# A change to a kernel

A Trainium2 kernel in raw Bass. Each change is traced through the code before it is run; then its result is given, and at the end why.

## The inputs

From the reference program:

~~~python
kernel_name = 'mk_xattn_seq_d1_seqx_r2_f32fa6'
~~~

The reference program's inputs, by name, type and shape:

~~~text
x: float32 [2, 2048, 640]
ctx_768: float32 [2, 128, 384]
L0_xattn_Wq: float32 [640, 640]
L0_xattn_Wk: float32 [384, 640]
L0_xattn_Wv: float32 [384, 640]
L0_xattn_Wq_ca: float32 [4, 640]
L0_xattn_Wk_ca: float32 [384, 640]
L0_xattn_Wv_ca: float32 [384, 640]
L0_xattn_Wout: float32 [640, 640]
L0_xattn_b_out: float32 [640]
~~~

## The kernel

This version passes the check below. Parts that the changes do not touch are left out, as marked.

~~~python
import numpy as np
import concourse.bass as bass
from concourse import mybir
from contextlib import ExitStack
F32, F32R = mybir.dt.float32, mybir.dt.float32r
ALU, ACT, AX = mybir.AluOpType, mybir.ActivationFunctionType, mybir.AxisListType
P = 128
B, S, H = 2, 2048, 640
NH, D = 8, 80
CAD = 384
NT = 4
NK = P - NT
SCALE = float(D) ** -0.5
TILES = S // P
KT = H // P
CT = CAD // P
SETS, R = 2, 4
BANK = 512
SLOTS = 32
HALF = H // 2
GROUPS = TILES // 2
G2 = 2 * P
YW = (NT - 1) * NH
YC = 2 * YW + 1
CW = 2 * NK + NH * NT
STRIDE = 1096
MMW = KT * STRIDE
QUADS = SETS * TILES
EW = R * CAD
E_BUFS, HI_BUFS, LO_BUFS = 3, 3, 2
UNITS = 2 * CT
UNITS_B = TILES * UNITS
V_BANK = (6, 2, 6)
OWN = 2
EARLY = 5
HERE = 3
LEFT = ({0: (0, 1), 1: (1,)}, {1: (2, 3), 2: (3,)})
RIGHT = ({2: (4,), 3: (4, 5)}, {3: (6,), 4: (6, 7)})
def head_pieces():
    return [[(h, max(h * D, j * P) - j * P, min((h + 1) * D, (j + 1) * P) - j * P) for h in range(NH)
             if h * D < (j + 1) * P and (h + 1) * D > j * P] for j in range(KT)]
def head_strips(pieces):
    before = [max([h * D - j * P for j in range(KT) for p in pieces[j] if p[0] == h] + [0]) for h in range(NH)]
    after = [max(P - D - (h * D - j * P) for j in range(KT) for p in pieces[j] if p[0] == h) for h in range(NH)]
    at = [before[0]]
    for h in range(1, NH):
        at.append(at[-1] + D + max(after[h - 1], before[h]))
    return at, at[-1] + D + max(after[NH - 1], 0)
def gather_pairs():
    index = np.linspace(0, CAD - 1, S).astype(np.int64)
    assert (index == (np.arange(S) * (CAD - 1)) // (S - 1)).all()
    return [(i, c) for i in range(TILES)
            for c in range(index[i * P] // P, index[i * P + P - 1] // P + 1)]
def y_left(k, j):
    return LEFT[k].get(j, ())
def y_right(k, j):
    return RIGHT[k].get(j, ())
def mm_at(j, k):
    if k == 0:
        return j * STRIDE, CW
    width = [3 * NK + YW * (len(y_left(a, j)) + len(y_right(a, j))) for a in range(2)]
    return j * STRIDE + CW + (width[0] if k == 2 else 0), width[k - 1]
def ps_at(j, k):
    return 0 if k == 0 else YW * (2 - len(y_left(k - 1, j)))
def s_at(j, h):
    k = 1 + h // 3 if h < 6 else 0
    at = mm_at(j, k)[0] + (YW * len(y_left(k - 1, j)) if k else 0)
    return at + (h % 3 if k else h - 6) * NK
def build(nc, x, ctx_in, wq, wk, wv, wqca, wkca, wvca, wout, bout, out):
# ... lines 70 to 76 left out
    with ctx:
        def sb(name, shape, dt=F32):
            return ctx.enter_context(nc.sbuf_tensor(name, shape, dt))
        def sem(name):
            return ctx.enter_context(nc.semaphore(name))
# ... lines 82 to 86 left out
        with nc.sbuf_tensor("wv_in", [P, 2, CT, H], F32) as wv_in:
            pass
        wo_hi = sb("wo_hi", [P, KT, H], F32R)
        with nc.sbuf_tensor("wo_in", [P, KT, H], F32) as wo_in:
            pass
        wo_lo = sb("wo_lo", [P, KT, H], F32R)
        v_tok = sb("v_tok", [P, B, H])
        vs_hi = sb("vs_hi", [P, strip_w], F32R)
        vs_lo = sb("vs_lo", [P, strip_w], F32R)
        with nc.sbuf_tensor("e_hi", [P, HI_BUFS, EW], F32R) as e_hi, nc.sbuf_tensor("vcab", [NH * NT, H], F32) as vcab:
            pass
        mm_hi = sb("mm_hi", [P, MMW], F32R)
        with (nc.sbuf_tensor("e_lo", [P, LO_BUFS, EW], F32R) as e_lo, nc.sbuf_tensor("e2nd", [P, EW], F32) as e2nd,
              nc.sbuf_tensor("ns0", [P, 2, CAD], F32) as ns0):
            pass
        mm_lo = sb("mm_lo", [P, MMW], F32R)
        xin = sb("xin", [P, 2, H])
        with nc.sbuf_tensor("kT", [P, NH, B * P], F32) as kT:
# ... lines 105 to 127 left out
        with (nc.sbuf_tensor("ctx_tok", [P, B, CAD], F32) as ctx_tok, nc.sbuf_tensor("ctxT", [P, CT, B, P], F32) as ctxT):
            pass
        with (nc.sbuf_tensor("ns1", [P, 2, CAD], F32) as ns1, nc.sbuf_tensor("p2T", [NH * NT, G2], F32) as p2T,
              nc.sbuf_tensor("e01", [P, 2, EW], F32) as e01):
            pass
        aTm = sb("aTm", [P, R, CAD], F32R)
        with (nc.sbuf_tensor("xT_used", [P, H], F32), nc.sbuf_tensor("tmp", [P, YW, NH, 2], F32) as tmp,
              nc.sbuf_tensor("tmp_rest", [P, H - 2 * NH * YW + H], F32), nc.sbuf_tensor("bias", [P, H], F32) as bias):
# ... lines 136 to 138 left out
        with nc.sbuf_tensor("wqT", [P, NH, H], F32) as wqT:
            with nc.sbuf_tensor("raw1", [P, KT * SETS, R, P], F32) as raw1:
                pass
            with (nc.sbuf_tensor("wk_in", [P, 2, CT, H], F32) as wk_in,
                  nc.sbuf_tensor("wq_in", [P, KT, H], F32) as wq_in, nc.sbuf_tensor("wqca_in", [NT, H], F32) as wqca_in,
                  nc.sbuf_tensor("v_ca", [B * NT, H], F32) as v_ca):
                pass
        with (nc.sbuf_tensor("pT_hi", [P, NH, G2], F32R) as pT_hi, nc.sbuf_tensor("pT_lo", [P, NH, G2], F32R) as pT_lo,
              nc.sbuf_tensor("oT_hi", [P, KT, G2], F32R) as oT_hi, nc.sbuf_tensor("oT_lo", [P, KT, G2], F32R) as oT_lo,
              nc.sbuf_tensor("res", [P, 2, H], F32) as res):
            pass
        gT = sb("gT", [P, SETS, S], F32R)
        ybuf = sb("ybuf", [P, TILES, 3 * NH // 2, YC], F32R)
        aTs = sb("aTs", [P, SETS, R, CAD], F32R)
        PS = ctx.enter_context(nc.psum_tensor("PS", [P, 8, BANK], F32))
        def flat(first, banks=2):
            return PS[:, first:first + banks, :].rearrange("p b n -> p (b n)")
        def slot(T, k):
            return (3 * T + k) % 4
        def s_ps(T, h):
            k = 1 + h // 3 if h < 6 else 0
            at = (2 * YW + h % 3 * NK) if k else (h - 6) * NK
            return PS[:, slot(T, k), at:at + NK]
        def g_ps(T):
            return PS[:, slot(T, 0), 2 * NK:CW].rearrange("p (h t) -> p h t", h=NH)
        def y_ps(T, k):
            at = slot(T, k) * BANK
            w = 2 * YW + 3 * NK
            return PS[:, :, :].rearrange("p b n -> p (b n)")[:, at:at + 2 * w].rearrange("p (a n) -> p a n", a=2)[:, :, 0:2 * YW]\
                .rearrange("p a (h d) -> p a h d", h=2)
        def y_to(i, k, lo):
            at = lo * (YW + 1)
            return ybuf[:, i].rearrange("p (a q t) d -> p q a t d", a=2, t=3)[:, k - 1, :, 1:3, at:at + YW]
        def y_of(i, h):
            m = h // 2
            rows = ybuf[:, i].rearrange("p k d -> p (k d)")
            return rows[:, (3 * m + 2) * YC:(3 * m + 3) * YC] if h % 2 else rows[:, 3 * m * YC:(3 * m + 2) * YC]
        def y_cols(h):
            return YC if h % 2 else 2 * YC
        def e_of(p):
            return e2nd[:, :] if p % E_BUFS == 2 else e01[:, p % E_BUFS, :]
        def sT_bank(p):
            return 3 * (p % 2)
        def mm_two(half, j, h):
            at, step = s_at(j, h), s_at(j, h + 1) - s_at(j, h)
            return half[:, at:at + 2 * step].rearrange("p (r k) -> p r k", r=2)[:, :, 0:NK]
        def mm_heads(half, j, k):
            at = s_at(j, (6, 0, 3)[k])
            n = 2 if k == 0 else 3
            return half[:, at:at + n * NK].rearrange("p (h k) -> p h k", h=n)
        def mm_g(half):
            return half[:, :].rearrange("p (j n) -> p j n", j=KT)[:, :, 2 * NK:CW]
        def y_runs(j):
            runs = []
            for k in range(2):
                at, w = mm_at(j, k + 1)
                if y_left(k, j):
                    runs.append((at, y_left(k, j)))
                if y_right(k, j):
                    runs.append((at + w - YW * len(y_right(k, j)), y_right(k, j)))
            return runs
        YRUNS = [(j, at, hs) for j in range(KT) for at, hs in y_runs(j)]
        def strip(half, j, h):
            at = strip_at[h] - (h * D - j * P)
            return half[:, at:at + P]
        def pT_ps_of(i):
            return flat((0, 2)[i]) if i < OWN else flat(4)
        def pT_rows(i):
            return NK if i < OWN else P
        def oT_bank(g, j):
            return (4, 0, 1, 6, 7)[j] if g == 0 else 6 + j % 2
        def out_bank(i):
            return 2 * (1 - i) if i < OWN else 2 * (i % 2)
        def ns_of(s):
            return (ns0, ns1)[s]
        raw_kept = nc.dram_tensor("raw_kept", (P, KT * NH, P), F32, kind="Internal").ap()
        ex_kept = nc.dram_tensor("ex_kept", (B, TILES, P, NH * P), F32, kind="Internal").ap()
# ... lines 216 to 229 left out
        sc_ps, neg_made, exp_made, yh_made, yl_made = sem("sc_ps"), sem("neg_made"), sem("exp_made"), sem("yh_made"), sem("yl_made")
# ... lines 231 to 236 left out
        aT_ps, aTa_made, aTd_made = sem("aT_ps"), sem("aTa_made"), sem("aTd_made")
        sT_ps, e_made, eha_made, ehd_made, elo_made, pv_done = (sem("sT_ps"), sem("e_made"), sem("eha_made"), sem("ehd_made"),
                                                                sem("elo_made"), sem("pv_done"))
        acc_done = sem("acc_done")
        nsa_made, nsd_made, nT_ps, rl_made, tmp_made, s2_made = (sem("nsa_made"), sem("nsd_made"), sem("nT_ps"), sem("rl_made"),
                                                                 sem("tmp_made"), sem("s2_made"))
        m2_made, s2d_made, e2_made, l2_made, r2_made, p2_made = (sem("m2_made"), sem("s2d_made"), sem("e2_made"), sem("l2_made"),
# ... lines 244 to 249 left out
        out_ps, xbias, res_made = sem("out_ps"), sem("xbias"), sem("res_made")
# ... lines 251 to 255 left out
        def _(sp):
            def load_x(b, i):
                sp.dma_start(xin[:, i % 2, :], x_rows[b * S + i * P:b * S + (i + 1) * P, :]).then_inc(x_in[i % 2], 16)
# ... lines 259 to 276 left out
            for b in range(B):
                for i in range(TILES):
                    T = b * TILES + i
# ... lines 280 to 292 left out
                def load_ex(i):
                    sp.dma_start(ex[:, i % 2].rearrange("p h k -> p (h k)"), ex_kept[b, i]).then_inc(ex_in[i % 2], 16)
# ... lines 295 to 300 left out
                for h in range(NH):
                    sp.dma_start(vcab[h * NT:(h + 1) * NT, h * D:(h + 1) * D], v_tok[NK:P, b, h * D:(h + 1) * D]).then_inc(vcab_in, 16)
                sp.wait_ge(pT_ps, b * TILES + 1)
                load_ex(2)
                sp.wait_ge(pv_done, (b + 1) * QUADS)
                sp.dma_start(bias[:, :], bout.partition_broadcast(P)).then_inc(bias_in, 16)
                sp.wait_ge(pT_ps, b * TILES + 2)
                load_ex(3)
                for i in range(TILES):
                    T = b * TILES + i
                    if i + 4 < TILES:
                        sp.wait_ge(pT_ps, T + 3)
                        load_ex(i + 4)
                    sp.wait_ge(res_made, T + 1)
                    sp.dma_start(out_rows[T * P:(T + 1) * P, :], res[:, i % 2, :]).then_inc(stored[i % 2], 16)
                    if i + 2 < TILES:
# ... lines 317 to 329 left out
        def _(pool):
# ... lines 331 to 355 left out
            def ones(shape, axes):
                view = one[:, 0:1]
                for a in range(axes):
                    view = view.unsqueeze(2)
                return view.broadcast_to(shape)
            def g_columns(b):
                nc.gpsimd.tensor_tensor(mm_g(mm_hi), wca[:, :, :, :].rearrange("p j h t -> p j (h t)"), ones([P, KT, NH * NT], 1),
                                        ALU.mult).then_inc(mmgh_made, 1)
                pool.wait_ge(mmgh_made, b + 1)
                nc.gpsimd.tensor_tensor(mm_g(mm_lo), wca[:, :, :, :].rearrange("p j h t -> p j (h t)"), mm_g(mm_hi).bitcast(F32),
                                        ALU.subtract).then_inc(mmy_made, 1)
# ... lines 367 to 383 left out
            def value_strips(b):
                for h in range(NH):
                    nc.gpsimd.tensor_tensor(vs_hi[:, strip_at[h]:strip_at[h] + D], v_tok[:, b, h * D:(h + 1) * D], ones([P, D], 0), ALU.mult)\
                        .then_inc(vsh_made, 1)
                for h in range(NH):
                    pool.wait_ge(vsh_made, b * NH + h + 1)
                    nc.gpsimd.tensor_tensor(vs_lo[:, strip_at[h]:strip_at[h] + D], v_tok[:, b, h * D:(h + 1) * D],
                                            vs_hi[:, strip_at[h]:strip_at[h] + D].bitcast(F32), ALU.subtract).then_inc(vsl_made, 1)
            def normalise(b, i):
                T = b * TILES + i
                pool.wait_ge(rinv_made, T + 1)
                nc.gpsimd.tensor_tensor(ex[:, i % 2, :, 0:NK], ex[:, i % 2, :, 0:NK],
                                        rinv[:, i % 2, :].unsqueeze(2).broadcast_to([P, NH, NK]), ALU.mult).then_inc(norm_made, 1)
# ... lines 397 to 412 left out
            for b in range(B):
# ... lines 414 to 435 left out
                def gathered(i):
                    T = b * TILES + i
                    pool.wait_ge(ex_in[i % 2], (b * GROUPS + i // 2 + 1) * 16)
                    pool.wait_ge(p2x_made, 2 * b + (1 if i < EARLY else 2))
                    nc.gpsimd.tensor_tensor(ex[:, i % 2, :, NK:P], p2x[:, i, :].rearrange("p (h t) -> p h t", h=NH), ones([P, NH, NT], 1),
                                            ALU.mult).then_inc(px_made, 1)
                def add_bias(i):
                    T = b * TILES + i
                    pool.wait_ge(x_in[i % 2], (b * TILES + GROUPS + i // 2 + 1) * 16)
                    nc.gpsimd.tensor_tensor(xin[:, i % 2, :], xin[:, i % 2, :], bias[:, :], ALU.add).then_inc(xbias, 1)
# ... lines 446 to 457 left out
        def _(act):
# ... lines 459 to 467 left out
            for b in range(B):
                def xT(i):
                    T = b * TILES + i
                    act.wait_ge(xT_ps, T + 1)
                    if i >= 2:
                        act.wait_ge(sc_ps, 3 * (T - 1))
                    nc.scalar.activation(xT_hi[:, i % 2].rearrange("p k n -> p (k n)"), flat(4)[:, 0:H], ACT.Copy).then_inc(xTh_made, 1)
                def exps(i, k):
                    T = b * TILES + i
# ... lines 477 to 492 left out
                def g(i):
                    T = b * TILES + i
                    act.wait_ge(gT_ps, T + 1)
                    nc.scalar.activation(gT[:, :, i * P:(i + 1) * P], PS[:, 5, P:P + SETS * P].rearrange("p (s n) -> p s n", s=SETS),
                                         ACT.Copy).then_inc(gT_made, 1)
                xT(0)
                if b:
                    for u in range(2):
                        act.wait_ge(stored[u], b * GROUPS * 16)
                xT(1)
                exps(0, 0)
                g(0)
                exps(0, 1)
                act.wait_ge(aTm_ps, b + 1)
                act.wait_ge(aTm_zero, b + 1)
                for r in range(R):
                    nc.scalar.activation(aTm[r * SLOTS:r * SLOTS + 16, r, :], PS[r * SLOTS:r * SLOTS + 16, 6, 0:CAD],
# ... lines 510 to 517 left out
                exps(TILES - 1, 2)
                act.wait_ge(aT_ps, 2 * b + 1)
                act.wait_ge(aTs_zero, 1)
                for r in (0, 2):
                    nc.scalar.activation(aTs[r * SLOTS:r * SLOTS + 18, 0, r, :], PS[r * SLOTS:r * SLOTS + 18, 6, 0:CAD], ACT.Copy)\
                        .then_inc(aTa_made, 1)
                def quad_exps(p):
                    N = b * QUADS + p
                    act.wait_ge(sT_ps, N + 1)
                    if p >= E_BUFS:
                        act.wait_ge(elo_made, N - E_BUFS + 1)
                    nc.scalar.activation(e_of(p), flat(sT_bank(p), 3), ACT.Exp, scale=SCALE).then_inc(e_made, 1)
                    if p % 2 == 0:
                        if p >= HI_BUFS:
                            act.wait_ge(pv_done, N - HI_BUFS + 1)
                        nc.scalar.activation(e_hi[:, p % HI_BUFS, :], flat(sT_bank(p), 3), ACT.Exp, scale=SCALE).then_inc(eha_made, 1)
                def take(s):
                    act.wait_ge(acc_done, b * SETS + s + 1)
                    nc.scalar.activation(ns_of(s)[0:2 * YC, 0, :], PS[0:2 * YC, 6, 0:CAD], ACT.Copy).then_inc(nsa_made, 1)
                for p in range(QUADS):
                    quad_exps(p)
                    if p == QUADS // 2 + 1:
                        take(0)
                def pT(i):
                    T, n = b * TILES + i, pT_rows(i)
                    act.wait_ge(pT_ps, T + 1)
                    if i >= 2:
                        act.wait_ge(oT_ps, (b * GROUPS + i // 2) * KT)
                    nc.scalar.activation(pT_hi[0:n, :, i % 2 * P:(i % 2 + 1) * P], pT_ps_of(i)[0:n].rearrange("p (h n) -> p h n", h=NH),
                                         ACT.Copy).then_inc(pTh_made, 1)
                def take_p2T():
                    act.wait_ge(p2x_ps, 2 * b + 1)
                    nc.scalar.activation(p2T[:, :], PS[0:NH * NT, 5, 0:G2], ACT.Copy).then_inc(p2T_made, 1)
                def take_p2x(n):
                    i0, i1, bank, at = ((OWN, EARLY, 5, G2), (EARLY, TILES, 7, 0))[n]
                    act.wait_ge(p2x_ps, 2 * b + n + 1)
                    nc.scalar.activation(p2x[:, i0:i1].rearrange("p i n -> p (i n)"), PS[:, bank, at:at + (i1 - i0) * 32], ACT.Copy)\
                        .then_inc(p2x_made, 1)
# ... lines 556 to 558 left out
                def oT(g):
                    if g:
                        act.wait_ge(out_ps, b * TILES + 2 * g)
                    for j in range(KT):
                        act.wait_ge(oT_ps, (b * GROUPS + g) * KT + j + 1)
                        nc.scalar.activation(oT_hi[:, j, :], PS[:, oT_bank(g, j), 0:G2], ACT.Copy).then_inc(oTh_made, 1)
                def soft2(n):
                    act.wait_ge(s2d_made, 2 * b + n + 1)
                    g0, g1 = ((0, NH), (NH, CT * NH))[n]
                    nc.scalar.activation(e2[:, g0:g1, :], e2[:, g0:g1, :], ACT.Exp, scale=-1.0).then_inc(e2_made, 1)
                def next_high(n):
                    j, k = n // 3, n % 3
                    nc.scalar.activation(mm_heads(mm_hi, j, k), mm_heads(mm_lo, j, k).bitcast(F32), ACT.Copy).then_inc(mmh_made, 1)
# ... lines 572 to 589 left out
        def _(dve):
# ... lines 591 to 615 left out
            for b in range(B):
                def xT(i):
                    T = b * TILES + i
                    dve.wait_ge(xTh_made, T + 1)
                    nc.vector.tensor_tensor(xT_lo[:, i % 2].rearrange("p k n -> p (k n)"), flat(4)[:, 0:H],
                                            xT_hi[:, i % 2].bitcast(F32).rearrange("p k n -> p (k n)"), ALU.subtract).then_inc(xTl_made, 1)
                def least(i, k):
                    T = b * TILES + i
                    dve.wait_ge(sc_ps, 3 * T + k + 1)
                    h0, h1 = ((6, 8), (0, 3), (3, 6))[k]
                    at = 2 * YW if k else 0
                    nc.vector.tensor_reduce(neg[:, i % 2, h0:h1], PS[:, slot(T, k), at:at + (h1 - h0) * NK].rearrange("p (h k) -> p h k", h=h1 - h0),
                                            AX.X, ALU.min).then_inc(neg_made, 1)
                def g_rep(T):
                    return g_ps(T).unsqueeze(2).broadcast_to([P, NH, 2, NT])
                def gs_half(i, lo):
                    return gs[:, i % 2, :, 8 * lo:8 * lo + 8].rearrange("p h (a t) -> p h a t", a=2)
                def g(i):
                    T = b * TILES + i
                    if T >= 2:
                        dve.wait_ge(gT_ps, T - 1)
                    nc.vector.tensor_copy(gs_half(i, 0).bitcast(F32R), g_rep(T)).then_inc(gsh_made, 1)
                    dve.wait_ge(gsh_made, T + 1)
                    nc.vector.tensor_tensor(gs_half(i, 1).bitcast(F32R), g_rep(T), gs_half(i, 0), ALU.subtract).then_inc(gs_made, 1)
                def y_low(i, k):
                    T = b * TILES + i
                    dve.wait_ge(exp_made, 3 * T + k + 1)
                    nc.vector.tensor_tensor(y_to(i, k, 1), y_ps(T, k), y_to(i, k, 0).bitcast(F32), ALU.subtract).then_inc(yl_made, 1)
                def inv(i):
                    T = b * TILES + i
                    dve.wait_ge(exp_made, 3 * T + 3)
                    if T >= 2:
                        dve.wait_ge(norm_made, T - 1)
                    nc.vector.reciprocal(rinv[:, i % 2, :], sums[:, i % 2, :]).then_inc(rinv_made, 1)
                def unit(i, n):
                    N = b * UNITS_B + i * UNITS + n
                    dve.wait_ge(mx_ps, N + 1)
                    nc.vector.tensor_reduce(mpart[:, n // 2, :, 2 * (n % 2):2 * (n % 2) + 2, i].rearrange("p s k -> p k s"),
                                            PS[:, 6 + N % 2, :].rearrange("p (k s n) -> p k s n", k=2, s=SETS), AX.X, ALU.max)\
                        .then_inc(mx_made, 1)
# ... lines 656 to 671 left out
                def as_half(c, lo):
                    return as_[:, c, :, 0:16].rearrange("p h (a l t) -> p h a l t", a=2, l=2)[:, :, :, lo, :]
                def ca(c):
                    return caT[:, c, b, :].unsqueeze(1).unsqueeze(1).broadcast_to([P, NH, 2, NT])
# ... lines 676 to 709 left out
                def as_max(t):
                    return as_[:, :, :, t].rearrange("p c h -> p (c h)")
# ... lines 712 to 718 left out
                for n, (s, r) in enumerate(((0, 1), (0, 3), (1, 0), (1, 1), (1, 2), (1, 3))):
                    if n % 2 == 0:
                        dve.wait_ge(aT_ps, 2 * b + s + 1)
                    nc.vector.tensor_copy(aTs[r * SLOTS:r * SLOTS + 18, s, r, :], PS[r * SLOTS:r * SLOTS + 18, 6 + s, 0:CAD]).then_inc(aTd_made, 1)
                inv(TILES - 1)
                def take(s):
                    dve.wait_ge(pv_done, b * QUADS + (s + 1) * TILES)
                    nc.vector.tensor_copy(ns_of(s)[0:2 * YC, 1, :], PS[0:2 * YC, 7, 0:CAD]).then_inc(nsd_made, 1)
                for p in range(QUADS):
                    N = b * QUADS + p
                    if p % 2:
                        dve.wait_ge(e_made, N + 1)
                        if p >= HI_BUFS:
                            dve.wait_ge(pv_done, N - HI_BUFS + 1)
                        nc.vector.tensor_copy(e_hi[:, p % HI_BUFS, :], e_of(p)).then_inc(ehd_made, 1)
                        dve.wait_ge(ehd_made, b * QUADS // 2 + p // 2 + 1)
                    else:
                        dve.wait_ge(eha_made, b * QUADS // 2 + p // 2 + 1)
                    if p >= LO_BUFS:
                        dve.wait_ge(pv_done, N - LO_BUFS + 1)
                    nc.vector.tensor_tensor(e_lo[:, p % LO_BUFS, :], e_of(p), e_hi[:, p % HI_BUFS, :].bitcast(F32), ALU.subtract)\
                        .then_inc(elo_made, 1)
                    if p == QUADS // 2:
                        take(0)
                take(1)
                def heads_sum(c):
                    ps = PS[:, 5 + c, 0:NH * YC].rearrange("p (h d) -> p h d", h=NH)
                    dve.wait_ge(nT_ps, CT * b + c + 1)
                    nc.vector.reciprocal(rl[:, c, :], ps[:, :, YW]).then_inc(rl_made, 1)
                    dve.wait_ge(rl_made, CT * b + c + 1)
                    for half in range(2):
                        last = nc.vector.tensor_tensor(tmp[:, :, :, half].rearrange("p d h -> p h d"), ps[:, :, half * (YW + 1):half * (YW + 1) + YW],
                                                       rl[:, c, :].unsqueeze(2).broadcast_to([P, NH, YW]), ALU.mult)
                    last.then_inc(tmp_made, 1)
                    dve.wait_ge(tmp_made, CT * b + c + 1)
                    nc.vector.tensor_reduce(s2[:, c * NH:(c + 1) * NH, 1:NT],
                                            tmp[:, :, :, :].rearrange("p (q t) h a -> p q t (h a)", t=NT - 1), AX.X, ALU.add).then_inc(s2_made, 1)
                def soft2(n):
                    g0, g1 = ((0, NH), (NH, CT * NH))[n]
                    dve.wait_ge(s2_made, CT * b + (1, CT)[n])
                    nc.vector.tensor_reduce(m2[:, g0:g1], s2[:, g0:g1, :], AX.X, ALU.min).then_inc(m2_made, 1)
                    dve.wait_ge(m2_made, 2 * b + n + 1)
                    nc.vector.tensor_tensor(e2[:, g0:g1, :], s2[:, g0:g1, :], m2[:, g0:g1].unsqueeze(2).broadcast_to([P, g1 - g0, NT]), ALU.subtract)\
                        .then_inc(s2d_made, 1)
                def probs2(n):
                    g0, g1 = ((0, NH), (NH, CT * NH))[n]
                    dve.wait_ge(e2_made, 2 * b + n + 1)
                    nc.vector.tensor_reduce(l2[:, g0:g1], e2[:, g0:g1, :], AX.X, ALU.add).then_inc(l2_made, 1)
                    dve.wait_ge(l2_made, 2 * b + n + 1)
                    nc.vector.reciprocal(r2[:, g0:g1], l2[:, g0:g1]).then_inc(r2_made, 1)
                    dve.wait_ge(r2_made, 2 * b + n + 1)
                    nc.vector.tensor_tensor(p2[:, :, :].rearrange("p c (h t) -> p (c h) t", t=NT)[:, g0:g1, :], e2[:, g0:g1, :],
                                            r2[:, g0:g1].unsqueeze(2).broadcast_to([P, g1 - g0, NT]), ALU.mult).then_inc(p2_made, 1)
                def pT(i):
                    T, n = b * TILES + i, pT_rows(i)
                    dve.wait_ge(pTh_made, T + 1)
                    nc.vector.tensor_tensor(pT_lo[0:n, :, i % 2 * P:(i % 2 + 1) * P], pT_ps_of(i)[0:n].rearrange("p (h n) -> p h n", h=NH),
                                            pT_hi[0:n, :, i % 2 * P:(i % 2 + 1) * P].bitcast(F32), ALU.subtract).then_inc(pTl_made, 1)
                def oT(g):
                    for j in range(KT):
                        dve.wait_ge(oTh_made, (b * GROUPS + g) * KT + j + 1)
                        nc.vector.tensor_tensor(oT_lo[:, j, :], PS[:, oT_bank(g, j), 0:G2], oT_hi[:, j, :].bitcast(F32), ALU.subtract)\
                            .then_inc(oTl_made, 1)
                def add_x(i):
                    T, u = b * TILES + i, i % 2
                    dve.wait_ge(out_ps, T + 1)
                    dve.wait_ge(xbias, T + 1)
                    if T >= 2:
                        dve.wait_ge(stored[u], (b * GROUPS + i // 2) * 16)
                    nc.vector.tensor_tensor(res[:, u, :].rearrange("p (f n) -> p f n", f=2), PS[:, out_bank(i):out_bank(i) + 2, 0:HALF],
                                            xin[:, u, :].rearrange("p (f n) -> p f n", f=2), ALU.add).then_inc(res_made, 1)
                def next_low(n):
                    j, k = n // 3, n % 3
                    dve.wait_ge(mmh_made, 4 * KT + n + 1)
                    nc.vector.tensor_tensor(mm_heads(mm_lo, j, k), mm_heads(mm_lo, j, k).bitcast(F32), mm_heads(mm_hi, j, k).bitcast(F32), ALU.subtract)\
                        .then_inc(mml_made, 1)
# ... lines 795 to 818 left out
        def _(pe):
# ... lines 820 to 864 left out
            for b in range(B):
                def xT(i):
                    T = b * TILES + i
                    pe.wait_ge(x_in[i % 2], (b * TILES + i // 2 + 1) * 16)
                    if i >= 2:
                        pe.wait_ge(gT_made, T - 1)
                    if i >= 1:
                        pe.wait_ge(xTl_made, T)
                    for j in range(KT):
                        last = nc.tensor.transpose(flat(4)[:, j * P:(j + 1) * P], xin[:, i % 2, j * P:(j + 1) * P], ident[:, :])
                    last.then_inc(xT_ps, 1)
                def g_stack(i):
                    T = b * TILES + i
                    if i + 1 < TILES:
                        pe.wait_ge(xTl_made, T + 2)
                    pe.wait_ge(gs_made, T + 1)
                    for s in range(SETS):
                        last = nc.tensor.transpose(PS[:, 5, P + s * P:P + (s + 1) * P],
                                                   gs[:, i % 2, s * R:(s + 1) * R, :].rearrange("p r n -> p (r n)"), ident[:, :])
                    last.then_inc(gT_ps, 1)
                def unit(i, n):
                    N = b * UNITS_B + i * UNITS + n
                    if n == 0:
                        pe.wait_ge(gT_made, b * TILES + i + 1)
                    if N >= 2:
                        pe.wait_ge(mx_made, N - 1)
                    c, r0 = n // 2, 2 * (n % 2)
                    for k in range(2):
                        last = mul(PS[:, 6 + N % 2, k * G2:(k + 1) * G2].rearrange("p (s n) -> p s n", s=SETS), aTm[:, r0 + k, c * P:(c + 1) * P],
                                   gT[:, :, i * P:(i + 1) * P], start=True, stop=True)
                    last.then_inc(mx_ps, 1)
                AT = (3, 12, 21, 35, 39, 43)
                def step(i):
                    T = b * TILES + i
# ... lines 899 to 968 left out
                                                   as_[:, c, s * R:(s + 1) * R, :].rearrange("p r n -> p (r n)"), ident[:, :])
                    last.then_inc(aT_ps, 1)
                def sT(p):
                    N = b * QUADS + p
                    s, kt = p // TILES, p % TILES
                    if p == 0:
                        pe.wait_ge(exp_made, 3 * (b + 1) * TILES - 2)
                        pe.wait_ge(yl_made, 2 * (b + 1) * TILES - 1)
                    elif p == 1:
                        pe.wait_ge(yl_made, 2 * (b + 1) * TILES)
                    elif p % 2 == 0:
                        pe.wait_ge(eha_made, b * QUADS // 2 + p // 2)
                    else:
                        pe.wait_ge(e_made, N - 1)
                    for r in range(R):
                        if p == 0 and r % 2:
                            pe.wait_ge(aTd_made, 6 * b + r // 2 + 1)
                        elif p == 0:
                            pe.wait_ge(aTa_made, 2 * b + r // 2 + 1)
                        if p == TILES:
                            pe.wait_ge(aTd_made, 6 * b + 3 + r)
                        at = r * CAD
                        while at < (r + 1) * CAD:
                            to = min((r + 1) * CAD, (at // BANK + 1) * BANK)
                            last = mul(flat(sT_bank(p), 3)[:, at:to], gT[:, s, kt * P:(kt + 1) * P], aTs[:, s, r, at - r * CAD:to - r * CAD],
                                       start=True, stop=True, skip_group_check=True)
                            at = to
                    last.then_inc(sT_ps, 1)
                def pv(p):
                    N = b * QUADS + p
                    s, kt = p // TILES, p % TILES
                    if p == 0:
                        pe.wait_ge(z_made, b + 1)
                        pe.wait_ge(aTa_made, 2 * (b + 1))
                        pe.wait_ge(aTd_made, 6 * (b + 1))
                        pe.wait_ge(mx_made, (b + 1) * UNITS_B)
                    if p % 2:
                        pe.wait_ge(ehd_made, b * QUADS // 2 + p // 2 + 1)
                    else:
                        pe.wait_ge(eha_made, b * QUADS // 2 + p // 2 + 1)
                    for r in range(R):
                        if kt == 0 and s == 1 and r == 0:
                            pe.wait_ge(nsa_made, SETS * b + 1)
                        if kt == 0 and s == 1 and r == 2:
                            pe.wait_ge(nsd_made, SETS * b + 1)
                        mul(PS[0:y_cols(r), 6 + r // 2, 0:CAD], y_of(kt, s * R + r), e_hi[:, p % HI_BUFS, r * CAD:(r + 1) * CAD],
                            start=(kt == 0 and r % 2 == 0), stop=False, skip_group_check=True)
                    pe.wait_ge(elo_made, N + 1)
                    for r in range(R):
                        last = mul(PS[0:y_cols(r), 6 + r // 2, 0:CAD], y_of(kt, s * R + r), e_lo[:, p % LO_BUFS, r * CAD:(r + 1) * CAD],
                                   start=False, stop=(kt == TILES - 1 and r % 2 == 1), skip_group_check=True)
                        if kt == TILES - 1 and r == 1:
                            last.then_inc(acc_done, 1)
                    last.then_inc(pv_done, 1)
                def nT(c):
                    for n in range(2 * SETS):
                        last = nc.tensor.transpose(PS[:, 5 + c, n * 2 * YC:(n + 1) * 2 * YC], ns_of(n // 2)[0:2 * YC, n % 2, c * P:(c + 1) * P],
                                                   ident[0:2 * YC, 0:2 * YC])
                    last.then_inc(nT_ps, 1)
                def gather(ns, n):
                    i0, bank, first = ((OWN, 5, G2), (EARLY, 7, 0))[n]
                    for m in ns:
                        i, c = pairs[m]
                        at = first + (i - i0) * 32
                        last = mul(PS[:, bank, at:at + 32], sel[:, m, :], p2[:, c, :], skip_group_check=True,
                                   start=(m == 0 or pairs[m - 1][0] != i), stop=(m + 1 == len(pairs) or pairs[m + 1][0] != i))
                    last.then_inc(p2x_ps, 1)
                def pT(i):
                    T, n = b * TILES + i, pT_rows(i)
                    if i < OWN:
                        pe.wait_ge(ex_in[i], (b * GROUPS + 1) * 16)
                        if i == 0:
                            pe.wait_ge(eha_made, (b + 1) * QUADS // 2)
                        else:
                            pe.wait_ge(e_made, (b + 1) * QUADS)
                    else:
                        pe.wait_ge(px_made, b * (TILES - OWN) + i - OWN + 1)
                        pe.wait_ge(pTl_made, T)
                    for h in range(NH):
                        last = nc.tensor.transpose(pT_ps_of(i)[0:n, h * P:(h + 1) * P], ex[:, i % 2, h, 0:n], ident[:, :])
                    last.then_inc(pT_ps, 1)
                sT(0)
                sT(1)
                for p in range(QUADS):
                    if p + 2 < QUADS:
                        sT(p + 2)
                    else:
                        pT(p + 2 - QUADS)
                    pv(p)
                pe.wait_ge(nsa_made, SETS * (b + 1))
                pe.wait_ge(nsd_made, SETS * (b + 1))
                nT(0)
                def own_heads():
# ... lines 1062 to 1080 left out
                    for j in range(KT):
                        mul(PS[:, oT_bank(0, j), 0:G2], vcab[:, j * P:(j + 1) * P], p2T[:, :], start=False, stop=True,
                            skip_group_check=True).then_inc(oT_ps, 1)
                def heads_T(g):
                    pe.wait_ge(pTl_made, b * TILES + 2 * g + 2)
# ... lines 1086 to 1096 left out
                def output(g, u):
                    T = b * TILES + 2 * g + u
                    if g:
                        pe.wait_ge(res_made, T if g == 1 and u == 0 else T - 1)
                    else:
                        pe.wait_ge(oTl_made, (b * GROUPS) * KT + (1, KT)[u])
                    for j in range(KT):
                        pe.wait_ge(oTl_made, (b * GROUPS + g) * KT + j + 1)
                        if g + 1 == GROUPS and u and j + 1 == KT and b + 1 < B:
                            next_xT()
                        for n, (l, rr) in enumerate(((oT_hi, wo_hi), (oT_hi, wo_lo), (oT_lo, wo_hi))):
                            for f in range(2):
                                last = mul(PS[:, out_bank(2 * g + u) + f, 0:HALF], l[:, j, u * P:(u + 1) * P], rr[:, j, f * HALF:(f + 1) * HALF],
                                           start=(j == 0 and n == 0), stop=(j == KT - 1 and n == 2))
                    last.then_inc(out_ps, 1)
                def next_xT():
                    pe.wait_ge(x_in[0], (b + 1) * TILES * 16 + 16)
                    pe.wait_ge(pTl_made, (b + 1) * TILES)
                    for j in range(KT):
                        last = nc.tensor.transpose(flat(4)[:, j * P:(j + 1) * P], xin[:, 0, j * P:(j + 1) * P], ident[:, :])
                    last.then_inc(xT_ps, 1)
# ... lines 1118 to 1138 left out
_INS = ['x', 'ctx_768', 'L0_xattn_Wq', 'L0_xattn_Wk', 'L0_xattn_Wv', 'L0_xattn_Wq_ca', 'L0_xattn_Wk_ca', 'L0_xattn_Wv_ca',
        'L0_xattn_Wout', 'L0_xattn_b_out']
def kernel(**inputs):
# ... lines 1142 to 1145 left out
    for name in _INS:
        a = np.ascontiguousarray(inputs[name])
        arrays[f"in_{name}"] = a
        args.append(nc.dram_tensor(f"in_{name}", a.shape, mybir.dt.from_np(a.dtype), kind="ExternalInput").ap())
    args.append(nc.dram_tensor("out_0", (B, S, H), F32, kind="ExternalOutput").ap())
# ... lines 1151 to 1154 left out
~~~

## The check

Each version is built for the chip and then run in the instruction-level simulator with its race detector on. The run must end, and the outputs must be finite and agree with the reference within bounds. A version can fail by a data race, a semaphore race, a deadlock, NaN or inf, wrong values, a read of memory that it has not written, or a refusal by the build. The simulator fills memory that was never written with NaN and refuses most reads of bytes that still belong to an earlier tile. The race detector takes semaphore waits and drains, with what follows from them, as order. Queue order serves between TensorE's matmuls and transposes, except in the row-tile case below; on another engine it does not order a compute instruction's write after an earlier compute instruction's read, whatever the distance. It also counts as data races, when nothing orders them, two engines on one PSUM bank and 32-partition quadrant, reads included; two matmuls from different row tiles of one tiling mode into one bank and quadrant; and two Pool instructions in which different Q7 cores both read or both write the same 16 partitions, the cores being counted from each operand's start partition. A wait on an engine's compute instruction covers its earlier compute instructions. Most reads of SBUF or PSUM bytes last written under another tensor's name are refused, padding included.

## Change 1, to the kernel above

~~~diff
--- before.py
+++ after.py
@@ -25,9 +25,10 @@
 CW = 2 * NK + NH * NT
 STRIDE = 1096
 MMW = KT * STRIDE
-QUADS = SETS * TILES
-EW = R * CAD
-E_BUFS, HI_BUFS, LO_BUFS = 3, 3, 2
+PAIRS = SETS * TILES * R // 2
+EW = 2 * CAD
+BUFS = 4
+RING = 3
 UNITS = 2 * CT
 UNITS_B = TILES * UNITS
 V_BANK = (6, 2, 6)
@@ -93,11 +94,10 @@
         v_tok = sb("v_tok", [P, B, H])
         vs_hi = sb("vs_hi", [P, strip_w], F32R)
         vs_lo = sb("vs_lo", [P, strip_w], F32R)
-        with nc.sbuf_tensor("e_hi", [P, HI_BUFS, EW], F32R) as e_hi, nc.sbuf_tensor("vcab", [NH * NT, H], F32) as vcab:
+        with nc.sbuf_tensor("e_hi", [P, BUFS, EW], F32R) as e_hi, nc.sbuf_tensor("vcab", [NH * NT, H], F32) as vcab:
             pass
         mm_hi = sb("mm_hi", [P, MMW], F32R)
-        with (nc.sbuf_tensor("e_lo", [P, LO_BUFS, EW], F32R) as e_lo, nc.sbuf_tensor("e2nd", [P, EW], F32) as e2nd,
-              nc.sbuf_tensor("ns0", [P, 2, CAD], F32) as ns0):
+        with (nc.sbuf_tensor("e_lo", [P, BUFS, EW], F32R) as e_lo, nc.sbuf_tensor("ns0", [P, 2, CAD], F32) as ns0):
             pass
         mm_lo = sb("mm_lo", [P, MMW], F32R)
         xin = sb("xin", [P, 2, H])
@@ -128,7 +128,7 @@
         with (nc.sbuf_tensor("ctx_tok", [P, B, CAD], F32) as ctx_tok, nc.sbuf_tensor("ctxT", [P, CT, B, P], F32) as ctxT):
             pass
         with (nc.sbuf_tensor("ns1", [P, 2, CAD], F32) as ns1, nc.sbuf_tensor("p2T", [NH * NT, G2], F32) as p2T,
-              nc.sbuf_tensor("e01", [P, 2, EW], F32) as e01):
+              nc.sbuf_tensor("e", [P, BUFS, EW], F32) as e):
             pass
         aTm = sb("aTm", [P, R, CAD], F32R)
         with (nc.sbuf_tensor("xT_used", [P, H], F32), nc.sbuf_tensor("tmp", [P, YW, NH, 2], F32) as tmp,
@@ -175,10 +175,8 @@
             return rows[:, (3 * m + 2) * YC:(3 * m + 3) * YC] if h % 2 else rows[:, 3 * m * YC:(3 * m + 2) * YC]
         def y_cols(h):
             return YC if h % 2 else 2 * YC
-        def e_of(p):
-            return e2nd[:, :] if p % E_BUFS == 2 else e01[:, p % E_BUFS, :]
         def sT_bank(p):
-            return 3 * (p % 2)
+            return 2 * (p % RING)
         def mm_two(half, j, h):
             at, step = s_at(j, h), s_at(j, h + 1) - s_at(j, h)
             return half[:, at:at + 2 * step].rearrange("p (r k) -> p r k", r=2)[:, :, 0:NK]
@@ -237,7 +235,6 @@
         aT_ps, aTa_made, aTd_made = sem("aT_ps"), sem("aTa_made"), sem("aTd_made")
         sT_ps, e_made, eha_made, ehd_made, elo_made, pv_done = (sem("sT_ps"), sem("e_made"), sem("eha_made"), sem("ehd_made"),
                                                                 sem("elo_made"), sem("pv_done"))
-        acc_done = sem("acc_done")
         nsa_made, nsd_made, nT_ps, rl_made, tmp_made, s2_made = (sem("nsa_made"), sem("nsd_made"), sem("nT_ps"), sem("rl_made"),
                                                                  sem("tmp_made"), sem("s2_made"))
         m2_made, s2d_made, e2_made, l2_made, r2_made, p2_made = (sem("m2_made"), sem("s2d_made"), sem("e2_made"), sem("l2_made"),
@@ -302,7 +299,7 @@
                     sp.dma_start(vcab[h * NT:(h + 1) * NT, h * D:(h + 1) * D], v_tok[NK:P, b, h * D:(h + 1) * D]).then_inc(vcab_in, 16)
                 sp.wait_ge(pT_ps, b * TILES + 1)
                 load_ex(2)
-                sp.wait_ge(pv_done, (b + 1) * QUADS)
+                sp.wait_ge(pv_done, (b + 1) * PAIRS)
                 sp.dma_start(bias[:, :], bout.partition_broadcast(P)).then_inc(bias_in, 16)
                 sp.wait_ge(pT_ps, b * TILES + 2)
                 load_ex(3)
@@ -521,22 +518,24 @@
                 for r in (0, 2):
                     nc.scalar.activation(aTs[r * SLOTS:r * SLOTS + 18, 0, r, :], PS[r * SLOTS:r * SLOTS + 18, 6, 0:CAD], ACT.Copy)\
                         .then_inc(aTa_made, 1)
-                def quad_exps(p):
-                    N = b * QUADS + p
+                def pair_exps(p):
+                    N = b * PAIRS + p
                     act.wait_ge(sT_ps, N + 1)
-                    if p >= E_BUFS:
-                        act.wait_ge(elo_made, N - E_BUFS + 1)
-                    nc.scalar.activation(e_of(p), flat(sT_bank(p), 3), ACT.Exp, scale=SCALE).then_inc(e_made, 1)
+                    if p >= BUFS:
+                        act.wait_ge(elo_made, N - BUFS + 1)
+                    ps = PS[:, sT_bank(p):sT_bank(p) + 2, 0:CAD]
+                    nc.scalar.activation(e[:, p % BUFS, :].rearrange("p (r n) -> p r n", r=2), ps, ACT.Exp, scale=SCALE).then_inc(e_made, 1)
                     if p % 2 == 0:
-                        if p >= HI_BUFS:
-                            act.wait_ge(pv_done, N - HI_BUFS + 1)
-                        nc.scalar.activation(e_hi[:, p % HI_BUFS, :], flat(sT_bank(p), 3), ACT.Exp, scale=SCALE).then_inc(eha_made, 1)
+                        if p >= BUFS:
+                            act.wait_ge(pv_done, N - BUFS + 1)
+                        nc.scalar.activation(e_hi[:, p % BUFS, :].rearrange("p (r n) -> p r n", r=2), ps, ACT.Exp, scale=SCALE)\
+                            .then_inc(eha_made, 1)
                 def take(s):
-                    act.wait_ge(acc_done, b * SETS + s + 1)
+                    act.wait_ge(pv_done, b * PAIRS + (s + 1) * PAIRS // 2 - 1)
                     nc.scalar.activation(ns_of(s)[0:2 * YC, 0, :], PS[0:2 * YC, 6, 0:CAD], ACT.Copy).then_inc(nsa_made, 1)
-                for p in range(QUADS):
-                    quad_exps(p)
-                    if p == QUADS // 2 + 1:
+                for p in range(PAIRS):
+                    pair_exps(p)
+                    if p == PAIRS // 2 + 1:
                         take(0)
                 def pT(i):
                     T, n = b * TILES + i, pT_rows(i)
@@ -722,23 +721,23 @@
                     nc.vector.tensor_copy(aTs[r * SLOTS:r * SLOTS + 18, s, r, :], PS[r * SLOTS:r * SLOTS + 18, 6 + s, 0:CAD]).then_inc(aTd_made, 1)
                 inv(TILES - 1)
                 def take(s):
-                    dve.wait_ge(pv_done, b * QUADS + (s + 1) * TILES)
+                    dve.wait_ge(pv_done, b * PAIRS + (s + 1) * PAIRS // 2)
                     nc.vector.tensor_copy(ns_of(s)[0:2 * YC, 1, :], PS[0:2 * YC, 7, 0:CAD]).then_inc(nsd_made, 1)
-                for p in range(QUADS):
-                    N = b * QUADS + p
+                for p in range(PAIRS):
+                    N = b * PAIRS + p
                     if p % 2:
                         dve.wait_ge(e_made, N + 1)
-                        if p >= HI_BUFS:
-                            dve.wait_ge(pv_done, N - HI_BUFS + 1)
-                        nc.vector.tensor_copy(e_hi[:, p % HI_BUFS, :], e_of(p)).then_inc(ehd_made, 1)
-                        dve.wait_ge(ehd_made, b * QUADS // 2 + p // 2 + 1)
+                        if p >= BUFS:
+                            dve.wait_ge(pv_done, N - BUFS + 1)
+                        nc.vector.tensor_copy(e_hi[:, p % BUFS, :], e[:, p % BUFS, :]).then_inc(ehd_made, 1)
+                        dve.wait_ge(ehd_made, b * PAIRS // 2 + p // 2 + 1)
                     else:
-                        dve.wait_ge(eha_made, b * QUADS // 2 + p // 2 + 1)
-                    if p >= LO_BUFS:
-                        dve.wait_ge(pv_done, N - LO_BUFS + 1)
-                    nc.vector.tensor_tensor(e_lo[:, p % LO_BUFS, :], e_of(p), e_hi[:, p % HI_BUFS, :].bitcast(F32), ALU.subtract)\
+                        dve.wait_ge(eha_made, b * PAIRS // 2 + p // 2 + 1)
+                        if p >= BUFS:
+                            dve.wait_ge(pv_done, N - BUFS + 1)
+                    nc.vector.tensor_tensor(e_lo[:, p % BUFS, :], e[:, p % BUFS, :], e_hi[:, p % BUFS, :].bitcast(F32), ALU.subtract)\
                         .then_inc(elo_made, 1)
-                    if p == QUADS // 2:
+                    if p == PAIRS // 2:
                         take(0)
                 take(1)
                 def heads_sum(c):
@@ -969,56 +968,51 @@
                                                    as_[:, c, s * R:(s + 1) * R, :].rearrange("p r n -> p (r n)"), ident[:, :])
                     last.then_inc(aT_ps, 1)
                 def sT(p):
-                    N = b * QUADS + p
-                    s, kt = p // TILES, p % TILES
+                    N = b * PAIRS + p
+                    s, kt, q = p // (2 * TILES), p // 2 % TILES, p % 2
                     if p == 0:
                         pe.wait_ge(exp_made, 3 * (b + 1) * TILES - 2)
-                        pe.wait_ge(yl_made, 2 * (b + 1) * TILES - 1)
+                        pe.wait_ge(yl_made, 2 * (b + 1) * TILES - 2)
                     elif p == 1:
                         pe.wait_ge(yl_made, 2 * (b + 1) * TILES)
-                    elif p % 2 == 0:
-                        pe.wait_ge(eha_made, b * QUADS // 2 + p // 2)
-                    else:
-                        pe.wait_ge(e_made, N - 1)
-                    for r in range(R):
-                        if p == 0 and r % 2:
-                            pe.wait_ge(aTd_made, 6 * b + r // 2 + 1)
-                        elif p == 0:
-                            pe.wait_ge(aTa_made, 2 * b + r // 2 + 1)
-                        if p == TILES:
-                            pe.wait_ge(aTd_made, 6 * b + 3 + r)
-                        at = r * CAD
-                        while at < (r + 1) * CAD:
-                            to = min((r + 1) * CAD, (at // BANK + 1) * BANK)
-                            last = mul(flat(sT_bank(p), 3)[:, at:to], gT[:, s, kt * P:(kt + 1) * P], aTs[:, s, r, at - r * CAD:to - r * CAD],
-                                       start=True, stop=True, skip_group_check=True)
-                            at = to
+                    elif p >= RING and (p - RING) % 2 == 0:
+                        pe.wait_ge(eha_made, b * PAIRS // 2 + (p - RING) // 2 + 1)
+                    elif p >= RING:
+                        pe.wait_ge(e_made, N - RING + 1)
+                    for r in range(2):
+                        if kt == 0 and s == 0 and r:
+                            pe.wait_ge(aTd_made, 6 * b + q + 1)
+                        elif kt == 0 and s == 0:
+                            pe.wait_ge(aTa_made, 2 * b + q + 1)
+                        else:
+                            if kt == 0:
+                                pe.wait_ge(aTd_made, 6 * b + 3 + 2 * q + r)
+                        last = mul(PS[:, sT_bank(p) + r, 0:CAD], gT[:, s, kt * P:(kt + 1) * P], aTs[:, s, 2 * q + r, :],
+                                   start=True, stop=True)
                     last.then_inc(sT_ps, 1)
                 def pv(p):
-                    N = b * QUADS + p
-                    s, kt = p // TILES, p % TILES
+                    N = b * PAIRS + p
+                    s, kt, q = p // (2 * TILES), p // 2 % TILES, p % 2
                     if p == 0:
                         pe.wait_ge(z_made, b + 1)
                         pe.wait_ge(aTa_made, 2 * (b + 1))
                         pe.wait_ge(aTd_made, 6 * (b + 1))
                         pe.wait_ge(mx_made, (b + 1) * UNITS_B)
-                    if p % 2:
-                        pe.wait_ge(ehd_made, b * QUADS // 2 + p // 2 + 1)
+                    if kt == 0 and s == 1 and q:
+                        pe.wait_ge(nsd_made, SETS * b + 1)
+                    elif kt == 0 and s == 1:
+                        pe.wait_ge(nsa_made, SETS * b + 1)
+                    if q:
+                        pe.wait_ge(ehd_made, b * PAIRS // 2 + p // 2 + 1)
                     else:
-                        pe.wait_ge(eha_made, b * QUADS // 2 + p // 2 + 1)
-                    for r in range(R):
-                        if kt == 0 and s == 1 and r == 0:
-                            pe.wait_ge(nsa_made, SETS * b + 1)
-                        if kt == 0 and s == 1 and r == 2:
-                            pe.wait_ge(nsd_made, SETS * b + 1)
-                        mul(PS[0:y_cols(r), 6 + r // 2, 0:CAD], y_of(kt, s * R + r), e_hi[:, p % HI_BUFS, r * CAD:(r + 1) * CAD],
-                            start=(kt == 0 and r % 2 == 0), stop=False, skip_group_check=True)
+                        pe.wait_ge(eha_made, b * PAIRS // 2 + p // 2 + 1)
+                    for r in range(2):
+                        mul(PS[0:y_cols(r), 6 + q, 0:CAD], y_of(kt, s * R + 2 * q + r), e_hi[:, p % BUFS, r * CAD:(r + 1) * CAD],
+                            start=(kt == 0 and r == 0), stop=False, skip_group_check=True)
                     pe.wait_ge(elo_made, N + 1)
-                    for r in range(R):
-                        last = mul(PS[0:y_cols(r), 6 + r // 2, 0:CAD], y_of(kt, s * R + r), e_lo[:, p % LO_BUFS, r * CAD:(r + 1) * CAD],
-                                   start=False, stop=(kt == TILES - 1 and r % 2 == 1), skip_group_check=True)
-                        if kt == TILES - 1 and r == 1:
-                            last.then_inc(acc_done, 1)
+                    for r in range(2):
+                        last = mul(PS[0:y_cols(r), 6 + q, 0:CAD], y_of(kt, s * R + 2 * q + r), e_lo[:, p % BUFS, r * CAD:(r + 1) * CAD],
+                                   start=False, stop=(kt == TILES - 1 and r == 1), skip_group_check=True)
                     last.then_inc(pv_done, 1)
                 def nT(c):
                     for n in range(2 * SETS):
@@ -1038,22 +1032,22 @@
                     if i < OWN:
                         pe.wait_ge(ex_in[i], (b * GROUPS + 1) * 16)
                         if i == 0:
-                            pe.wait_ge(eha_made, (b + 1) * QUADS // 2)
+                            pe.wait_ge(eha_made, (b + 1) * PAIRS // 2)
                         else:
-                            pe.wait_ge(e_made, (b + 1) * QUADS)
+                            pe.wait_ge(e_made, (b + 1) * PAIRS)
                     else:
                         pe.wait_ge(px_made, b * (TILES - OWN) + i - OWN + 1)
                         pe.wait_ge(pTl_made, T)
                     for h in range(NH):
                         last = nc.tensor.transpose(pT_ps_of(i)[0:n, h * P:(h + 1) * P], ex[:, i % 2, h, 0:n], ident[:, :])
                     last.then_inc(pT_ps, 1)
-                sT(0)
-                sT(1)
-                for p in range(QUADS):
-                    if p + 2 < QUADS:
-                        sT(p + 2)
-                    else:
-                        pT(p + 2 - QUADS)
+                for p in range(RING):
+                    sT(p)
+                for p in range(PAIRS):
+                    if p + RING < PAIRS:
+                        sT(p + RING)
+                    elif p + 2 >= PAIRS:
+                        pT(p + 2 - PAIRS)
                     pv(p)
                 pe.wait_ge(nsa_made, SETS * (b + 1))
                 pe.wait_ge(nsd_made, SETS * (b + 1))
~~~

### Trace

1. The hunks, in order.
   - Constants: QUADS=32 becomes PAIRS=2·16·4/2=64. EW goes from 1536 to 768 columns. The three buffer counts become BUFS=4, and RING=3 is new.
   - SBUF: `e_hi` [P,4,768], `e_lo` [P,4,768], `e2nd` removed, `e01` replaced by `e` [P,4,768].
   - `e_of` removed; `sT_bank(p)` is now `2 * (p % RING)`, so banks 0-1, 2-3, 4-5.
   - Semaphore `acc_done` removed.
   - SP: the bias load waits for `pv_done` at (b+1)·64.
   - ACT: `pair_exps`, and `take` now on `pv_done`.
   - DVE: `take` counts, and the `e_hi`/`e_lo` loop over 64 pairs.
   - PE: `sT`, `pv`, the `pT` wait counts, and the main loop with three scores ahead.

2. Space. `e_hi` goes from 18432 to 12288 bytes; `e_lo` stays at 12288; `e` is 12288, as `e01` was. Nothing grows, and the tensors after each overlay keep their addresses. `vcab` moves to bytes 12288-14848 under `mm_hi`, and `ns0` to 12288-15360 under `mm_lo`. Both `mm` tensors have 21920 bytes, so both fit. Which wait holds the next batch's `mm` writes back from `vcab` and `ns0` lies partly in omitted lines, so nothing is concluded there.

3. Overlay of `e`. With `ns1` at 0-3072 and `p2T` up to 4096, `e` takes 4096-16384. `bias` starts at 6144+2560+1344+3776=13824, inside slot 3. Its load follows `sp.wait_ge(pv_done, (b + 1) * PAIRS)`. The last `pv` follows `elo_made` of the last pair, which follows every use of `e`. That one is ordered.

4. First trips of `sT`. Is bank 0 or 1 still in use? For T=15, slot is (45+k)%4, so banks 1, 2, 3; tile 14 with k=2 has bank 0. `sT(0)` waits `exp_made` 46 (tile 15, k=0) and `yl_made` 30 (tile 14, k=2). These cover the exps and low parts on banks 0 and 1, and `g_stack`'s `gs_made` wait covers the reader of `g_ps`. `sT(1)` writes banks 2-3 after `yl_made` 32, which covers tile 15, k=1 and 2. `sT(2)` meets no branch and writes banks 4-5. On the printed lines, `g_stack(14)` has already waited for `xTl_made` of tile 15, and `unit` for `gT_made`; the calls in `step` are partly left out. The old `sT(1)` used banks 4-5 after the same `yl_made` wait that now stands before `sT(2)`.

5. Operands of the first pairs. p=0: r=0 waits `aTa_made` 1 and reads `aTs` (0,0); r=1 waits `aTd_made` 1 for (0,1). p=1: `aTa_made` 2 for (0,2), `aTd_made` 2 for (0,3). At p=32 and 33, counts 3, 4, 5, 6 match DVE's order (1,0) to (1,3). Each product is 384 fp32 columns in one bank. The pair's ACT read of two banks, [P,2,384], matches the output view [P,2,384].

6. The ring in the middle. `sT(3)` returns to banks 0-1 and waits `eha_made` 1, the second ACT read of pair 0. `sT(4)` waits `e_made` 2, the only PSUM read of pair 1, since DVE makes odd pairs' `e_hi` from `e`. `sT(34)` waits `e_made` 32, pair 31. Within `sT`, reuse is ordered.

7. SBUF rings. Pair p reuses slot p%4. ACT's write of `e` waits `elo_made` N-3, pair p-4, and DVE's copy from `e` precedes that subtraction behind `ehd_made`. The `e_hi` and `e_lo` writes wait `pv_done` N-3 on either parity: for odd pairs the single wait ahead of the copy also precedes the subtraction. Consistent.

8. The switch of sets. Could it lock up? ACT's `take(0)` follows `pair_exps(33)` and waits `pv_done` 31, which is `pv(30)`, the last q=0 pair of set 0. `sT(33)` is issued at p=30 before `pv(30)`, and the ring waits of pairs 30 to 33 reach no `pv` beyond 29. `pv(32)` then waits `nsa_made`. DVE's `take(0)` follows its work on pair 32 and waits `pv_done` 32; `pv(33)` waits `nsd_made`. Every waiter has a producer that can go. ACT reads bank 6 while `pv(31)` writes bank 7, so that is not a collision. `start` falls on kt=0, r=0 once per bank and set, as accumulation needs.

9. Last trips. `sT(61)`, `sT(62)`, `sT(63)` are issued at p=58, 59, 60. Their banks: 61%3=1 gives 2-3; 62%3=2 gives 4-5; 63%3=0 gives 0-1. At p=61 neither branch runs. At p=62, `elif p + 2 >= PAIRS` calls `pT(0)`, and `pT_ps_of(0)` is `flat(0)`: eight transposes over banks 0-1. So `pT(0)` overwrites the banks of pair 63. Has ACT read pair 63 by then?

10. The waits of `pT(0)`: `ex_in[0]`, and `pe.wait_ge(eha_made, (b + 1) * PAIRS // 2)`, 32 for b=0. Increment 32 of `eha_made` is the `e_hi` activation of pair 62, the last even pair. ACT's next instruction is the exp of pair 63 from `PS[:, 0:2, 0:CAD]`, counted by `e_made` 64. Nothing before `pT(0)` waits for that count: `pv(61)`, the preceding PE work, needs only `ehd_made` 31 and `elo_made` 62, pair 61. The `e_made` 64 wait stands in `pT(1)`, one trip later, which writes banks 2-3, where pair 61 was. With the old two-way banks the last even quad held 0-2, so `eha_made` fitted; in a ring of three it does not.

11. Could another edge order the read? The exp of pair 63 itself waits `sT_ps` 64 and `elo_made` 60, both met earlier. The `ex_in[0]` wait is for a load of `ex`; its issuing line is omitted, but no printed line ties it to pair 63's exp. Both instructions are released by the end of the same activation, so ACT reads banks 0-1 while TensorE writes them. The Trainium skill's PSUM page says that two engines on one bank and quadrant at once raise a collision, with no arbitration. Transposed probabilities can also replace the scores of pair 63.

12. Weighing. Allocation, `e` slots, accumulation flags and the set switch close on the printed lines; the moved `vcab` and `ns0` rest partly on unseen ones. The fault met first is `pT(0)` against the exp of pair 63, in batch 0, an unordered write after read on banks 0-1. Wrong values could follow from it, but the race detector should report the missing order first. The forecast is a data race.

Verdict before the run: it fails with a data race (chance of passing: 3 in 100).

### Result

The version failed with a data race.

~~~text
PsumBankConflict: PSUM bank conflict (core 0): PE WRITE(PS) and the earlier Activation READ(PS) both use PSUM bank 0, partitions 0-31, and nothing orders them: the earlier instruction is Activation instruction #343 and engine PE is only synchronized with Activation instructions through #342.
Prior Instruction I-1485 : ACT Activation wait:S[elo_made]>=60 out=[dt.float32@e_set+2304:[[3072, 128], [1, 768]]] in=[dt.float32@PS_set:[[4096, 128], [512, 2], [1, 384]], 0, 0.11180339887498948, 0] func=ActivationFunctionType.Exp  update:S[e_made]++1
Current Instruction I-6576 :  PE Matmult wait:S[eha_made]>=32 out=[dt.float32@PS_set:[[4096, 124], [1, 128]]] in=[dt.float32@ident_set:[[128, 128], [1, 128]], dt.float32@ex_set:[[2048, 128], [1, 124]]] start_tensor_calc=True stop_tensor_calc=True is_transpose=True tile_size=(128, 128) tile_position=(0, 0) 
~~~

## Trying a fix

Steps 9 and 10 found it. The prior instruction, ACT waiting `elo_made` 60 and updating `e_made`, is pair 63's exp from banks 0-1; the current TensorE instruction, waiting `eha_made` 32 and writing 124 partitions, is `pT(0)`. That wait must become `e_made` 64.

~~~diff
--- before.py
+++ after.py
@@ -1032,8 +1032,5 @@
                     if i < OWN:
                         pe.wait_ge(ex_in[i], (b * GROUPS + 1) * 16)
-                        if i == 0:
-                            pe.wait_ge(eha_made, (b + 1) * PAIRS // 2)
-                        else:
-                            pe.wait_ge(e_made, (b + 1) * PAIRS)
+                        pe.wait_ge(e_made, (b + 1) * PAIRS)
                     else:
                         pe.wait_ge(px_made, b * (TILES - OWN) + i - OWN + 1)
~~~

`e_made` 64 is the exp of pair 63, ACT's last read of the ring, so `pT(0)` and `pT(1)` both follow it. No lock arises: that exp needs `sT(63)`, issued at p=60, and `elo_made` 60, neither of which needs `pv(62)`. The remaining risk is a hidden fault: `vcab` and `ns0` moved to 12288 under `mm_hi` and `mm_lo`, and the waits before the next batch's writes there are partly left out. Chance of passing: 82 in 100.

The patched version passed the check.

The run confirms that with `e_made` 64 ahead of `pT(0)` the check passes, `vcab` and `ns0` included; the patched version was not run on a chip. It cures the fault and gives up the overlap of `pT(0)` with pair 63's exp. "That wait must become `e_made` 64" is too strict: calling `pT(0)` and then `pT(1)` after `pv(63)` should also do (not run), since `ehd_made` 32 follows that exp. `pT(1)` has to stay second, because the waits on `pT_ps` count the tiles in order.

## Why change 1 failed

The rule is that a wait for an engine's compute instruction covers that one and its earlier compute instructions, not the next in its queue; here the check's own terms give it, with every PSUM reader of a reused bank to be covered. Before the change, bank parity protected `pT(0)`: the last odd quad sat in 3-5. The Trainium skill's PSUM page means that a chip is exposed too, and scores could be overwritten before they are read; not run.

The trace in hindsight. The forecast was right. Steps 9 and 10 decided it, and the run of the failing version bears them out.

Step 3 is false in its terms: "6144+2560+1344+3776=13824". `tmp` is 24·8·2·4 = 1536 bytes and `tmp_rest` is 896·4 = 3584, so the sum is 6144+2560+1536+3584. The total 13824 holds, and so does the place of `bias` in slot 3.

Steps 2 and 4 left `vcab`, `ns0` and the calls in `step` partly open. The patched version keeps that layout and those waits, so the check finds no fault there; this says nothing of a chip.

To carry over. When a PSUM ring changes its depth, recompute which bank each of the last trips occupies, and match the first later writer of that bank to a wait covering that trip's last reader on the other engine, not just a reader one trip earlier.
